# A change to a kernel

A Trainium2 kernel in Tile. Each change is traced through the code before it is run; then its result is given, and at the end why.

## The inputs

From the reference program:

~~~python
kernel_name = 'mk_perceiver_d2_seqx_r2_80a6e5'
~~~

The reference program's inputs, by name, type and shape:

~~~text
x: float32 [8, 64, 512]
ctx_1024: float32 [8, 1601, 512]
L0_xattn_Wq: float32 [512, 512]
L0_xattn_bq: float32 [512]
L0_xattn_Wk: float32 [512, 512]
L0_xattn_bk: float32 [512]
L0_xattn_Wv: float32 [512, 512]
L0_xattn_bv: float32 [512]
L0_xattn_Wo: float32 [512, 512]
L0_xattn_bo: float32 [512]
L0_attn_W_qkva: float32 [1536, 512]
L0_attn_gamma: float32 [512]
L0_ffn_router_w: float32 [512, 8]
L0_ffn_router_b: float32 [8]
L0_ffn_expert_w: float32 [8, 512, 512]
L0_ffn_expert_b: float32 [8, 512]
L1_xattn_Wk: float32 [512, 512]
L1_xattn_Wv: float32 [512, 512]
L1_xattn_bv: float32 [512]
L1_xattn_Wq: float32 [512, 512]
L1_xattn_bq: float32 [512]
L1_xattn_Wo: float32 [512, 512]
L1_xattn_bo: float32 [512]
L1_attn_Wq: float32 [512, 512]
L1_attn_bq: float32 [512]
L1_attn_Wl: float32 [512, 128]
L1_attn_bl: float32 [128]
L1_attn_Wk: float32 [128, 512]
L1_attn_bk: float32 [512]
L1_attn_Wv: float32 [128, 512]
L1_attn_bv: float32 [512]
L1_attn_Wo: float32 [512, 512]
L1_attn_bo: float32 [512]
L1_ffn_in_proj_w: float32 [1536, 512]
L1_ffn_in_proj_b: float32 [1536]
L1_ffn_out_proj_w: float32 [512, 512]
L1_ffn_out_proj_b: float32 [512]
L1_ffn_ln1_g: float32 [512]
L1_ffn_ln1_b: float32 [512]
L1_ffn_ln2_g: float32 [512]
L1_ffn_ln2_b: float32 [512]
L1_ffn_wg: float32 [512, 8]
L1_ffn_w1: float32 [8, 512, 2048]
L1_ffn_b1: float32 [8, 2048]
L1_ffn_w2: float32 [8, 2048, 512]
L1_ffn_b2: float32 [8, 512]
~~~

## The kernel

This version passes the check below. Parts that the changes do not touch are left out, as marked.

~~~python
from contextlib import ExitStack
import concourse.bass as bass
import concourse.tile as tile
from concourse import mybir
from concourse.bass import ts
from concourse.masks import make_identity
from concourse._compat import with_exitstack
F32 = mybir.dt.float32
AF = mybir.ActivationFunctionType
ALU = mybir.AluOpType
AX = mybir.AxisListType
PSUM = bass.MemoryType.PSUM
B, S, D = 8, 64, 512
NT = 4
DC = 4
# ... lines 16 to 19 left out
CH = [(0, 512), (512, 512), (1024, 512), (1536, 65)]
KC = [(0, 384), (384, 384), (768, 384), (1152, 449)]
SB = [(i * 128, min(128, SK - i * 128)) for i in range(13)]
COLS = {}
# ... lines 24 to 36 left out
def perceiver_kernel(ctx: ExitStack, tc: tile.TileContext, a: dict, out: bass.AP):
# ... lines 38 to 43 left out
    def name(s):
        count[0] += 1
        return f"{s}_{count[0]}"
    def ps(tag, shape=(128, 512), bufs=None):
        n = name(tag)
        return pools["psum"].tile(list(shape), F32, tag=tag, name=n, bufs=bufs)
    def sm(shape, tag, bufs=None):
# ... lines 51 to 61 left out
    def load_w(pool, tag, src, bufs=None):
# ... lines 63 to 75 left out
    def layer_norm(dst, src, g=None, b=None):
# ... lines 77 to 82 left out
        nc.vector.tensor_scalar(dst, src, mv[:, 0:1], rs, ALU.subtract, ALU.mult)
# ... lines 84 to 86 left out
    def transpose_rows(dst, src, scale=None, permute=False):
        for c in range(DC):
            p = ps("pt")
            for t in range(NT):
                nc.tensor.transpose(p[:, ts(t, 128)], src[:, t, ts(c, 128)], ident)
            if permute:
                nc.vector.tensor_copy(
                    dst[:, c, :].rearrange("p (n l) -> p l n", l=B),
                    p.rearrange("p (l n) -> p l n", l=B),
# ... lines 96 to 106 left out
    def linear_T(dst, w, xT, bias=None, boff=0, off0=0):
        for e in range(DC):
            p = ps("pp")
# ... lines 110 to 118 left out
    def evac_max(s, c, n, p, mx, i):
        nc.vector.tensor_scalar(
            s[:, c : c + n], p[:, :n], 1.0, None, ALU.mult, ALU.max, accum_out=mx[:, i : i + 1]
        )
    def softmax_exp(s, mx, scale):
        m = sm([128, 1], "sx_m")
        nc.vector.reduce_max(m, mx, axis=AX.X)
# ... lines 126 to 128 left out
        nc.scalar.activation(s, s, AF.Exp, bias=nm, scale=scale, accum_out=rs)
# ... lines 130 to 132 left out
    def transpose_probs(dst, s):
        for g in range(4):
            blocks = SB[4 * g : 4 * g + 4]
            p = ps("pt")
            for i, (s0, n) in enumerate(blocks):
# ... lines 138 to 154 left out
    def route(logits, iota, n=NT, oh=None, gate=None):
# ... lines 156 to 161 left out
        nc.vector.tensor_scalar(oh, d, 0.0, -float(E), ALU.is_equal, ALU.mult)
# ... lines 163 to 172 left out
    def transpose_small(dst, src):
        p = ps("pt")
# ... lines 175 to 178 left out
    def mm(p, w, m, start=True, stop=True, share=1.0):
        nc.tensor.matmul(p, w, m, start=start, stop=stop)
        n = m.free_size()
        clock[0] += share * max(2 * 0.85 * n, 230.0)
# ... lines 183 to 186 left out
        at = None
        def set(self, later=0.0):
            self.at = clock[0] + later
    def interleave(threads):
# ... lines 191 to 195 left out
        while live:
# ... lines 197 to 200 left out
            try:
                w = next(r[2])
# ... lines 203 to 208 left out
    def scan_norm(t, xn):
# ... lines 210 to 216 left out
        nc.gpsimd.tensor_scalar(nrm, mv[:, 1:2], rs, rs, ALU.mult, ALU.mult)
        nc.gpsimd.tensor_scalar(nrm, nrm, float(D), 1e-24, ALU.mult, ALU.max)
        nc.gpsimd.tensor_tensor(nrm, nrm, half[:, 0:1], ALU.pow)
        nc.gpsimd.tensor_scalar(nrm, nrm, rs, float(D) ** 0.5, ALU.mult, ALU.mult)
        nc.vector.tensor_scalar(xn, x[:, t, :], mv[:, 0:1], nrm, ALU.subtract, ALU.mult)
    def scan_tile(t, w, tile_, bank):
        xn = tile_("xn")
        p = bank()
# ... lines 225 to 232 left out
        def proj(i):
            p = bank()
# ... lines 235 to 245 left out
        nc.vector.tensor_tensor_scan(y, g, proj(1), 0.0, ALU.mult, ALU.add)
# ... lines 247 to 249 left out
        p = bank()
# ... lines 251 to 253 left out
    def fold(w, v, dst, turned, bank):
        for d in range(DC):
            p = bank()
# ... lines 257 to 264 left out
        for i in range(DC):
            for h in range(2):
                p = bank()[:, :256]
# ... lines 268 to 279 left out
    with ExitStack() as st:
        pools["psum"] = st.enter_context(tc.tile_pool(name="psum0", bufs=1, space=PSUM))
        xp = st.enter_context(tc.tile_pool(name="xp", bufs=1))
# ... lines 283 to 286 left out
        kT, kTt = {}, {}
# ... lines 288 to 292 left out
        qbds = [xp.tile([128, DC, 128], F32, tag=f"qbd{i}", name=f"qbd{i}") for i in range(2)]
        W = {}
        dbk = xp.tile([128, 2], F32, tag="dbk", name="dbk")
        def bank(*shape):
            return ps("bk", shape or (128, 512), 7)
# ... lines 298 to 302 left out
        def load_unit(b, u, between=None):
            A = {}
            for i, j in ((0, 0), (0, 1), (1, 0), (1, 1)):
                t = piece()
                k0 = 512 * u + 256 * i
                nc.sync.dma_start(
                    t, a["ctxT"][b, 256 * j : 256 * j + 256, k0 : k0 + 256].rearrange("(c p) s -> p c s", p=128)
                )
                A[i, j] = t
                if between:
                    between.pop(0)()
            S = [piece() for _ in range(4)]
            nc.gpsimd.tensor_add(S[0], A[1, 0], A[1, 1])
            nc.gpsimd.tensor_sub(S[1], S[0], A[0, 0])
            nc.gpsimd.tensor_sub(S[2], A[0, 0], A[1, 0])
            nc.gpsimd.tensor_sub(S[3], A[0, 1], S[1])
            pc[b, u] = (A[0, 0], A[0, 1], S[3], A[1, 1], S[0], S[1], S[2])
# ... lines 320 to 353 left out
        def run(steps):
            for _ in steps:
                pass
        def temp():
            return kvq.tile([128, 512], F32, tag="tm", name=name("tm"), bufs=3)
        def project_k(b, u):
            o = kvp.tile([128, DC, 512], F32, tag="kT", name=name("kT"), bufs=4)
            kT[b, u] = o
            A, Wk = pc[b, u], W["k"]
            def mm(i):
                p = bank()
                for e in range(2):
                    for d in range(2):
                        nc.tensor.matmul(
                            p[:, ts(e, 256)], Wk[i][:, d, ts(e, 128)], A[i][:, d, :], start=(d == 0), stop=(d == 1)
                        )
                return p
            def first(p):
                t = temp()
                for e in range(2):
                    nc.scalar.activation(
                        t[:, ts(e, 256)], p[:, ts(e, 256)], AF.Identity, bias=col("L0_xattn_bk", e)
                    )
                return t
            def mid(p, s, more):
                t = temp()
                if more:
                    for e in range(2):
                        nc.vector.scalar_tensor_tensor(
                            t[:, ts(e, 256)], p[:, ts(e, 256)], dbk[:, e : e + 1], s[:, ts(e, 256)], ALU.add, ALU.add
                        )
                else:
                    nc.vector.tensor_add(t, p, s)
                return t
            def put(i, j, p, s):
                nc.vector.tensor_add(
                    o[:, 2 * j : 2 * j + 2, ts(i, 256)], p.rearrange("p (e s) -> p e s", e=2),
                    s.rearrange("p (e s) -> p e s", e=2),
                )
            return winograd(mm, first, mid, put)
        def project_v(b, u):
            o = [kvq.tile([128, 2, D], F32, tag="vU", name=name("vU"), bufs=10) for _ in range(2)]
            for i in range(2):
                vU[b, u, i] = o[i]
            A, Wv = pc[b, u], W["v"]
            def mm(i):
                p = bank()
                for k in range(2):
                    for d in range(2):
                        nc.tensor.matmul(
                            p[:, ts(k, 256)], A[i][:, d, ts(k, 128)], Wv[i][:, d, :], start=(d == 0), stop=(d == 1)
                        )
                return p
            def first(p):
                t = temp()
                nc.scalar.copy(t, p)
                return t
            def mid(p, s, more):
                t = temp()
                nc.vector.tensor_add(t, p, s)
                return t
            def put(i, j, p, s):
                nc.vector.tensor_add(
                    o[i][:, :, ts(j, 256)], p.rearrange("p (k e) -> p k e", k=2), s.rearrange("p (k e) -> p k e", k=2)
                )
            return winograd(mm, first, mid, put)
        def tail_k(pr):
            o = kvq.tile([128, DC, 2, 65], F32, tag="kTt", name=name("kTt"), bufs=2)
            kTt[pr] = o
            for e in range(DC):
                p = bank()
                for d in range(DC):
                    nc.tensor.matmul(
                        p[:, :130], wk[:, d, ts(e, 128)], tails[pr][:, d].rearrange("p h s -> p (h s)"),
                        start=(d == 0), stop=(d == 3),
                    )
                nc.scalar.activation(
                    o[:, e].rearrange("p h s -> p (h s)"), p[:, :130], AF.Identity, bias=col("L0_xattn_bk", e)
                )
        def tails_v(pr):
            ct = tails[pr]
            done = []
            for e0 in (0, 2):
                p = bank()
                for e in range(2):
                    for d in range(DC):
                        nc.tensor.matmul(
                            p[:, ts(e, 130)], wv[:, d, ts(e0 + e, 128)], ct[:, d].rearrange("p h s -> p (h s)"),
                            start=(d == 0), stop=(d == 3),
                        )
                done.append((e0, p))
            for e0, p in done:
                nc.scalar.copy(ct[:, e0 : e0 + 2].rearrange("p e h s -> p (e h s)"), p[:, :260])
        def tail_v(b):
            v = kvq.tile([128, D], F32, tag="vT", name=name("vT"), bufs=2)
            vT[b] = v
            p = bank()
            for e in range(DC):
                nc.tensor.transpose(p[:65, ts(e, 128)], tails[b // 2][:, e, b % 2, :], ident)
            nc.vector.tensor_copy(v[:65, :], p[:65, :])
        def queries(b):
            q = qbds[b % 2]
            for h in range(4):
# ... lines 457 to 481 stand in the diff
            nc.vector.tensor_scalar_mul(nm, m, -scale)
            rs = sm([128, 2], "sx_rs")
            for i in range(2):
                nc.scalar.activation(s[i], s[i], AF.Exp, bias=nm[:, i : i + 1], scale=scale, accum_out=rs[:, i : i + 1])
            out[ec] = s, rs
        def values(b, k, e):
            if k == 12:
                return vT[b][:65, e : e + 64]
            return vU[b, k // 4, k % 4 // 2][:, k % 2, e : e + 64]
        def attend(b, ec, s, rs, pa, rq):
# ... lines 492 to 503 stand in the diff
                else:
                    nc.vector.tensor_copy(o, v)
                return pT
            def weigh(g, pT):
                kts = SB[2 * g : 2 * g + 2]
                n = kts[0][1]
                for j in range(len(kts)):
                    k = 2 * g + j
                    for i in range(2):
                        mm(
                            pa[64 * i : 64 * i + 64, ec, :], values(b, k, 128 * ec + 64 * i),
# ... lines 515 to 527 stand in the diff
                    old, due = due, [(g, turn(g)) for g in gs]
                    yield 0.6 * COPY
                    for g, pT in old:
                        weigh(g, pT)
                    yield 0.0
                yield 0.3 * COPY
                weigh(*due[0])
            rr = sm([128, 2], "sx_rr")
            nc.vector.reciprocal(rr, rs)
            r0 = 64 * (b % 2)
            for h in range(2):
                nc.vector.tensor_copy(
                    rq[r0 : r0 + 64, 4 * ec : 4 * ec + 4].rearrange("p (i h) -> p i h", h=2)[:, :, h],
                    rr[64 * h : 64 * h + 64, :],
                )
        def keep(b, pa, oU):
            for h in range(4):
                o = oU[32 * h : 32 * h + 32, :, ts(b % 2, 64)]
                v = pa[32 * h : 32 * h + 32, :, ts(h % 2, 64)]
                if h % 2:
                    nc.scalar.copy(o, v)
                else:
                    nc.vector.tensor_copy(o, v)
        def project_o(t, oU, rq):
            wo = []
            for e in range(DC):
                w = piece().rearrange("p a b -> p (a b)") if t < NT - 1 else last_wo[e]
                if t < NT - 1:
                    nc.sync.dma_start(w, a["L0_xattn_Wo"][ts(e, 128), :])
                wo.append(w)
            p = bank()
            for e in range(DC):
                flip(p[:, ts(e, 128)], oU[:, e, :])
            o = xq.tile([128, D], F32, tag="oX", name=name("o"), bufs=2)
            nc.vector.tensor_mul(
                o.rearrange("p (h d) -> p h d", h=16), p.rearrange("p (h d) -> p h d", h=16),
                rq.unsqueeze(2).to_broadcast([128, 16, 32]),
            )
            yield COPY
            p = bank()
            for e in range(DC):
                flip(p[:, ts(e, 128)], o[:, ts(e, 128)])
            oT = xq.tile([128, DC, 128], F32, tag="oX", name=name("oT"), bufs=2)
            for e in range(DC):
                nc.vector.tensor_scalar_add(oT[:, e, :], p[:, ts(e, 128)], col("L0_xattn_bv", e))
            yield COPY
            p = bank()
            for e in range(DC):
                mm(p, oT[:, e, :], wo[e], e == 0, e == 3)
            nc.vector.tensor_add(x[:, t, :], x[:, t, :], p)
        with tc.tile_pool(name="qp", bufs=1) as qp:
            load_kv("k", wk, 0)
            load_unit(0, 0, [lambda: load_kv("k", wk, 1)] + 3 * [lambda: None])
            for h in range(2):
                load_kv("v", wv, h)
            nc.sync.dma_start(x, a["x"].rearrange("(t p) d -> p t d", p=128))
            wq = load_w(qp, "wq", a["L0_xattn_Wq"])
            load_unit(0, 1)
            bo = load_row(qp, "L0_xattn_bo")
            load_tail(0)
            for q in qbds:
                nc.gpsimd.memset(q, 0.0)
            xn = qp.tile([128, NT, D], F32, tag="xn", name="xn")
            xnT = qp.tile([128, DC, D], F32, tag="xnT", name="xnT")
            combine("k", wk)
            nc.vector.tensor_sub(dbk, col2("L0_xattn_bk", 2), col2("L0_xattn_bk", 0))
            run(project_k(0, 0))
            combine("v", wv)
            run(project_v(0, 0))
            for t in range(NT):
                layer_norm(xn[:, t, :], x[:, t, :])
                nc.gpsimd.tensor_add(x[:, t, :], x[:, t, :], bo)
            for c in range(DC):
                p = bank()
                for t in range(NT):
                    nc.tensor.transpose(p[:, ts(t, 128)], xn[:, t, ts(c, 128)], ident)
                if c % 2:
                    nc.scalar.copy(xnT[:, c, :], p)
                else:
                    nc.vector.tensor_copy(xnT[:, c, :], p)
            for e in range(DC):
                p = bank()
                mm_T(p, [wq[:, c, :] for c in range(DC)], e * 128, xnT)
                nc.scalar.activation(qT[:, e, :], p, AF.Identity, bias=col("L0_xattn_bq", e))
        xq = st.enter_context(tc.tile_pool(name="xq", bufs=1))
        queries(0)
        run(project_k(0, 1))
        tail_k(0)
        run(project_v(0, 1))
        load_unit(0, 2)
        run(project_k(0, 2))
        got = {}
# ... lines 620 to 636 stand in the diff
        for b in range(B):
            if b == 1:
                zero = sm([128, 64], "zero", 1)
                nc.gpsimd.memset(zero, 0.0)
                for s in range(SLOTS):
                    nc.sync.dma_start(
                        xsd[ts(s, 128), :].rearrange("p (r c) -> p r c", c=64), zero.unsqueeze(1).to_broadcast([128, 8, 64])
                    )
            if b == B - 1:
                for i in (2, 1, 0, 3):
                    for c in range(0, DC, 2):
                        if i in (1, 2):
                            w = [piece().rearrange("p a b -> p (a b)") for _ in range(2)]
                        else:
                            w = kvq.tile([128, 2, D], F32, tag="vU", name=name("wl"), bufs=10)
                            w = [w[:, 0, :], w[:, 1, :]]
                        for k in range(2):
                            src = a["L0_xattn_Wo"] if i == 3 else a["L0_attn_W_qkva"][:, ts(i, D)]
                            nc.sync.dma_start(w[k], src[ts(c + k, 128), :])
                        (last_wo if i == 3 else w_scan[i]).extend(w)
                c3 = piece().rearrange("p a b -> p (a b)")
                nc.sync.dma_start(c3[:, :384], a["cst"][:, CTRI : CTRI + 384])
                tri0, ones0, iota0 = [c3[:, ts(i, 128)] for i in range(3)]
                nc.vector.tensor_mul(c3[:, 384:], iota0, ident)
                line = sm([128, 1], "sl_line", 1)
                nc.vector.reduce_sum(line, c3[:, 384:], axis=AX.X)
                steps = sm([128, NT], "sl_steps", 1)
                nc.vector.tensor_scalar_mul(steps, iota0[:, :NT], 128.0)
                rw0 = sm([128, DC, E], "rw0", 1)
                nc.sync.dma_start(rw0, a["L0_ffn_router_w"].rearrange("(p c) e -> p c e", c=DC))
                rb0 = sm([128, E], "rb0", 1)
                nc.sync.dma_start(rb0, a["L0_ffn_router_b"].partition_broadcast(128))
            if b % 2 == 0:
                oU = xq.tile([128, DC, 128], F32, tag="oX", name=name("oU"), bufs=2)
                rq = sm([128, 16], "rq")
            if b == B - 1:
                break
# ... lines 674 to 712 stand in the diff
            nc.vector.bn_stats(st_, x[:, t, :])
            mv = sm([128, 2], "ln_mv")
            nc.vector.bn_aggr(mv, st_)
            rs = sm([128, 1], "ln_rs")
            rsqrt(rs, mv[:, 1:2])
            nc.vector.tensor_scalar(
                xr.rearrange("p (c q) -> p c q", c=DC), x[:, t, :].rearrange("p (q c) -> p c q", c=DC),
                mv[:, 0:1], rs, ALU.subtract, ALU.mult,
            )
            yield NORM
            p = bank()
            for c in range(DC):
                flip(p[:, ts(c, 128)], xr[:, ts(c, 128)])
            nc.scalar.copy(xT, p)
            yield COPY
            p = bank()
            for c in range(DC):
                mm(p[:, :E], xT[:, ts(c, 128)], rw0[:, c, :], c == 0, c == 3)
            lg = sm([128, 1, E], "lg0", 2)
            nc.vector.tensor_add(lg[:, 0, :], p[:, :E], rb0)
            route(lg, iota0, 1, ohs[:, t : t + 1, :], gates[:, t : t + 1])
            nc.vector.tensor_scalar_mul(wgt[:, t, :], ohs[:, t, :], gates[:, t : t + 1])
            yield 2500.0
            routes[t].set()
        routes = [Event() for _ in range(NT)]
        ready = [Event() for _ in range(DC)]
        turned = [Event() for _ in range(DC)]
        xr = []
        def scan_route(t, bank, start=None):
            tiles = [free[t][:, i, :] for i in range(4)]
            if start:
                yield start
            else:
                scan_norm(t, tiles[0])
                yield NORM + 600.0
            xr.append(tiles[3])
            places = dict(xn=tiles[0], xnT=tiles[1], g=tiles[2], y=tiles[0])
            yield from scan_tile(t, w_scan, places.pop, bank)
            yield from route_tile(t, tiles[3], tiles[1], bank)
        def last_scores():
# ... lines 753 to 759 stand in the diff
            pa = ps("pa", (128, DC, 128))
            for ec in range(DC):
                if ec:
                    yield ready[ec]
                yield from attend(B - 1, ec, *last[ec], pa, rq)
                turned[ec].set()
            keep(B - 1, pa, oU)
            yield 1.5 * COPY
            yield from project_o(NT - 1, oU, rq)
            yield from scan_route(NT - 1, bank)
        def places():
            for t in (0, 1, 2, 3):
                yield routes[t]
            rank, total = bank()[:, : NT * E].rearrange("p (t e) -> p t e", e=E), bank()[:, :E]
            for t in range(NT):
                mm(rank[:, t:, :], tri0 if t == 0 else ones0, ohs[:, : NT - t, :] if t else ohs, t == 0, t == NT - 1)
            for t in range(NT):
                mm(total, ones0, ohs[:, t, :], t == 0, t == NT - 1)
            work = xq.tile([128, D], F32, tag="oX", name="work", bufs=2)
            full = work[:, : E * NT].rearrange("p (e k) -> p e k", e=E)
            nc.vector.tensor_tensor(
                full, total.unsqueeze(2).to_broadcast([128, E, NT]), steps.unsqueeze(1).to_broadcast([128, E, NT]), ALU.is_gt
            )
            used, upto = work[:, 32:40], work[:, 40:48]
            nc.vector.reduce_sum(used, full, axis=AX.X)
            nc.vector.tensor_tensor_scan(upto, ones0[:, :E], used, 0.0, ALU.mult, ALU.add)
            nc.vector.tensor_sub(used, upto, used)
            place = work[:, 64:96].rearrange("p (t e) -> p t e", e=E)
            nc.vector.scalar_tensor_tensor(
                place, used.unsqueeze(1).to_broadcast([128, NT, E]), 128.0, rank, ALU.mult, ALU.add
            )
            nc.vector.tensor_mul(place, place, ohs)
            pos = work[:, 96 : 96 + NT]
            nc.vector.reduce_sum(pos, place, axis=AX.X)
            nc.vector.tensor_copy(posi, pos)
            scatters = []
            for t in range(NT):
                i = nc.gpsimd.indirect_dma_start(
                    xsd, bass.IndirectOffsetOnAxis(ap=posi[:, t : t + 1], axis=0), free[t][:, 3, :], None
                )
                for other in scatters:
                    tc.declare_no_dep(i.ins, other.ins, reason="no two tokens have the same place")
                scatters.append(i)
            past = work[:, 128 : 128 + SLOTS * E].rearrange("p (s e) -> p s e", e=E)
            nc.vector.tensor_tensor(
                past, upto.unsqueeze(1).to_broadcast([128, SLOTS, E]),
                iota0[:, :SLOTS].unsqueeze(2).to_broadcast([128, SLOTS, E]), ALU.is_le,
            )
            whose = work[:, 256 : 256 + SLOTS]
            nc.vector.reduce_sum(whose, past, axis=AX.X)
            nc.vector.tensor_scalar(whose, whose, float(E - 1), 128.0, ALU.min, ALU.mult)
            nc.vector.tensor_scalar(wrow, whose, line, None, ALU.add)
        wqk = big("wqk", tag="one")
        wqk_b = sm([128, DC], "wqk_b", 1)
        def key_tile(nm, src=None):
            t = kvp.tile([128, DC, 512], F32, tag="kT", name=name(nm), bufs=4)
            if src is not None:
                nc.sync.dma_start(t, src.rearrange("(c p) e -> p c e", p=128))
            return t
        w_q = key_tile("wq1", a["L1_xattn_Wq"])
        def fold_qk():
            yield ready[3]
            w_k, turned_ = key_tile("wk1", a["L1_xattn_Wk"]), key_tile("wqT")
            yield 5000.0
            yield from fold([w_q[:, c, :] for c in range(DC)], [w_k[:, c, :] for c in range(DC)], wqk, turned_, bank)
            p = bank()
            for e in range(DC):
                for d in range(DC):
                    mm(p[:, e : e + 1], w_k[:, d, ts(e, 128)], col("L1_xattn_bq", d), d == 0, d == 3)
            nc.vector.tensor_copy(wqk_b, p[:, :DC])
        for t in range(NT - 1):
            scan_norm(t, free[t][:, 0, :])
        interleave(
            [(0, last_scores()), (1, last_tile()), (2, places()), (9, fold_qk())]
            + [(3 + t, scan_route(t, bank, turned[t + 1])) for t in range(NT - 1)]
# ... lines 835 to 837 left out
    wp = [ctx.enter_context(tc.tile_pool(name=f"wp{n}", bufs=n, reuse_waits="tile")) for n in (4, 10)]
    rings = [wp[1]] * 10 + [wp[0]] * 4
    def ring_tile():
        r = rings.pop(0)
        rings.append(r)
# ... lines 843 to 860 left out
    def row(nm, pool=None, bufs=3):
        r = (pool or md).tile([128, D], F32, tag="row", name=name("row"), bufs=bufs)
# ... lines 863 to 880 left out
    def add_cols(dst, p, nm, k=0):
        c0 = COLS[nm][0] + k
        nc.vector.tensor_add(
            chunks(dst), chunks(p), cols[:, c0 : c0 + DC].unsqueeze(2).to_broadcast([128, DC, 128])
# ... lines 885 to 887 left out
    def flip_tile(v):
        p = ps("pt")
# ... lines 890 to 892 left out
    x_in = [Event() for _ in range(NT)]
    q_in = [Event() for _ in range(NT)]
    s_in = [Event() for _ in range(NT)]
    x_mid = [Event() for _ in range(NT)]
    x_out = [Event() for _ in range(NT)]
    xns, probs1 = {}, {}
    def slots():
# ... lines 900 to 909 left out
        def turn(s):
            xsT[s] = t2("xsT")
            nc.scalar.copy(xsT[s], flip_tile(xs[s]))
# ... lines 913 to 919 left out
        for s in range(2):
            turn(s)
            yield 0.0
        for s in range(SLOTS):
            p = ps("pp")
# ... lines 925 to 933 left out
            if s + 2 < SLOTS:
                turn(s + 2)
# ... lines 936 to 938 left out
        gs = [t2("g") for _ in range(NT)]
        for t in range(NT):
            nc.gpsimd.indirect_dma_start(gs[t], None, ysd, bass.IndirectOffsetOnAxis(ap=posi[:, t : t + 1], axis=0))
        for t in range(NT):
            nc.vector.scalar_tensor_tensor(x[:, t, :], gs[t], gates[:, t : t + 1], x[:, t, :], ALU.mult, ALU.add)
# ... lines 944 to 951 left out
    def fold_vo():
        turned = big("wvT")
        wn["vo"] = big("wvo")
        yield from fold(wn["v"], wn["o"], wn["vo"], turned, lambda: ps("pp"))
        folded.set(COPY)
        p = ps("pa")
# ... lines 958 to 961 left out
    def expert_bias():
        p = ps("pa")
# ... lines 964 to 967 left out
        for t in range(NT):
            p = ps("pa")
# ... lines 970 to 973 left out
    def queries1(t):
# ... lines 975 to 977 left out
        if t == 0:
            qkT.append(big("qkT"))
        yield COPY
        p = ps("pp")
# ... lines 982 to 990 left out
    def context(bp, c):
        kts = []
        for h in range(2):
# ... lines 994 to 1000 left out
            kts.append(k)
        return kts
    def scores1(bp):
        yield q_in[bp]
        s = ml.tile([128, SK], F32, tag="s", name=name("s"))
        mx = sm([128, 4], "mx")
        for c, (c0, n) in enumerate(CH):
            if clock[0] < held[0]:
                yield held[0] - clock[0]
            p = ps("psc")
            if c < 3:
                kts = sooner.pop((bp, c)) if (bp, c) in sooner else context(bp, c)
            else:
                kt = ml.tile([128, 2, DC, n], F32, tag="ct", name=name("ct"))
                for h in range(2):
                    nc.sync.dma_start(
                        kt[:, h], a["ctxT"][2 * bp + h, :, c0 : c0 + n].rearrange("(c p) s -> p c s", p=128)
                    )
                kts = [[kt[:, h, d, :] for d in range(DC)] for h in range(2)]
            for d in range(DC):
                for h in range(2):
                    mm(
                        p[64 * h : 64 * h + 64, :n], kt_q(bp, d, h), kts[h][d],
                        d == 0, d == 3, 0.5,
                    )
            evac_max(s, c0, n, p, mx, c)
# ... lines 1027 to 1030 left out
        probs1[bp] = s, softmax_exp(s, mx, scale)
# ... lines 1032 to 1035 left out
    def latent_weights():
# ... lines 1037 to 1051 left out
        nc.vector.tensor_scalar(m16, m16, -1.0, 1e30, ALU.add, ALU.mult)
# ... lines 1053 to 1057 left out
    def attend1(bp):
# ... lines 1059 to 1064 left out
        acc = ps("pa")
        def load(c):
            c0, n = CH[c]
            if c < 3:
                cts = []
                for h in range(2):
                    k = []
                    for j in range(2):
                        ct = ring_tile()
                        c1 = c0 + 256 * j
                        nc.sync.dma_start(ct, a["ctx"][2 * bp + h, c1 : c1 + 256, :].rearrange("(k p) d -> p k d", p=128))
                        k += split(ct)
                    cts.append(k)
                return cts
            ct = ring_tile()
            for h in range(2):
                nc.sync.dma_start(ct[:n, h, :], a["ctx"][2 * bp + h, c0:, :])
            return [[ct[:, h, :]] for h in range(2)]
        def turn(c):
            blocks = SB[4 * c : 4 * c + 4]
            r = blocks[0][1]
            p = ps("pt")
            for i, (s0, _) in enumerate(blocks):
                flip(p[:r, ts(i, 128)], s[:, s0 : s0 + r])
            pT = t1("pT")
            w = len(blocks) * 128
            if c % 2:
                nc.scalar.copy(pT[:r, :w], p[:r, :w])
            else:
                nc.vector.tensor_copy(pT[:r, :w], p[:r, :w])
            return pT
        nxt = turn(0)
        yield COPY
        for c in range(4):
            pT, cts = nxt, load(c)
            if c < 3:
                nxt = turn(c + 1)
            r = SB[4 * c][1]
            for i in range(len(SB[4 * c : 4 * c + 4])):
                for h in range(2):
                    mm(
                        acc[64 * h : 64 * h + 64, :], pT[:r, 128 * i + 64 * h : 128 * i + 64 * h + 64], cts[h][i][:r],
# ... lines 1107 to 1117 left out
        p = ps("pp")
# ... lines 1119 to 1126 left out
    def latent(t):
# ... lines 1128 to 1132 left out
        p = ps("pp")
# ... lines 1134 to 1137 left out
        p = ps("pp")
# ... lines 1139 to 1141 left out
        p = ps("pp")
        proj_tile(p, [lw["kv"][:, 0, :]], ltT)
        kT = t2("kT")
        add_cols(kT, p, "L1_attn_bk")
        p = ps("pp")
# ... lines 1147 to 1150 left out
        banks = [ps("psc") for _ in range(2)]
        for e in range(DC):
            for b in range(2):
                for h in range(4):
                    r = slice(32 * h, 32 * h + 32)
                    k = slice(128 * e + 64 * b, 128 * e + 64 * b + 64)
                    o = 64 * (h % 2)
                    mm(banks[h // 2][o : o + 64, k], qT[r, k], kT[r, k], share=0.5)
        held[0] = clock[0] + 3.2 * COPY
        pbs, pTs = [], []
        for i in range(2):
# ... lines 1162 to 1172 left out
            pbs.append(pb)
        yield SMALL
        for i in range(2):
            p = flip_tile(pbs[i])
            pT = t2("pT")
            if i:
                nc.scalar.copy(pT, p)
            else:
                nc.vector.tensor_copy(pT, p)
            pTs.append(pT)
            yield 1.6 * COPY
        banks = [ps("pp") for _ in range(2)]
        for i in range(2):
            for e in range(DC):
                for b in range(2):
                    r = slice(64 * b, 64 * b + 64)
                    mm(
                        banks[b][64 * i : 64 * i + 64, ts(e, 128)], vr[r, 128 * e + 64 * i : 128 * e + 64 * i + 64],
                        pTs[i][r, ts(e, 128)], share=0.5,
                    )
        oT = t2("oT")
        for b in range(2):
            for h in range(4):
                r = slice(32 * h, 32 * h + 32)
# ... lines 1197 to 1203 left out
        p = ps("pp")
# ... lines 1205 to 1212 left out
        if t == NT - 1:
            latents.close()
            wp.append(ctx.enter_context(tc.tile_pool(name="wp2", bufs=14, reuse_waits="tile")))
# ... lines 1216 to 1236 left out
    x_t = [Event() for _ in range(3)]
    def group(v, g):
        return v.rearrange("p (l n) -> p l n", l=B)[:, :, 16 * g : 16 * g + 16]
    def part(v, c0, c1):
        return v.rearrange("p (g m) -> p g m", g=4)[:, :, c0:c1]
    def mha():
# ... lines 1243 to 1247 left out
        for k, (c0, c1) in enumerate(SPAN):
            if k:
                yield x_t[k]
            for i in range(2):
                if k == 0 and i == 1:
                    yield crossed
                    dst.append(big("kT"))
                m = c1 - c0
                es = 1 if m < 64 else 2
                for e0 in range(0, DC, 4 // es):
                    p = ps("pp")
                    for e in range(e0, e0 + 4 // es):
                        o = p[:, ts(e - e0, 4 * m)].rearrange("p (g m) -> p g m", g=4)
                        for c in range(DC):
                            mm(o, w[i][c][:, ts(e, 128)], part(mh["x"][:, c, :], c0, c1), c == 0, c == 3)
                    b0 = COLS["L1_ffn_in_proj_b"][0] + 4 * i + e0
                    n = 4 // es
                    nc.vector.tensor_add(
                        dst[i][:, e0 : e0 + n, :].rearrange("p e (g m) -> p e g m", g=4)[:, :, :, c0:c1],
# ... lines 1267 to 1271 left out
        def value(g):
            p = ps("pp")
# ... lines 1274 to 1277 left out
            vr.append(v)
        oT = big("oT")
        pbs = []
        def score(g):
            p = ps("psc")
# ... lines 1283 to 1295 left out
            pbs.append(pb)
        def turn(g):
            pT = t2("pT")
            nc.scalar.copy(pT, flip_tile(pbs[g]))
            return pT
        def weigh(g, pT):
            p = ps("pa")
            for h in range(4):
                mm(p[:, ts(h, 128)], vr[g][:, ts(h, 128)], pT[:, ts(h, 128)])
            for h in range(4):
                nc.scalar.activation(
                    group(oT[:, h, :], g), p[:, ts(h, 128)].rearrange("p (l n) -> p l n", l=B),
                    AF.Identity, bias=col("L1_ffn_in_proj_b", 8 + h),
                )
# ... lines 1310 to 1314 left out
        pT0 = turn(0)
        score(3)
        value(2)
        pT1 = turn(1)
        weigh(0, pT0)
        value(3)
        pT2 = turn(2)
        weigh(1, pT1)
        pT3 = turn(3)
        weigh(2, pT2)
        weigh(3, pT3)
        mh["o"], mh["wo"] = oT, wo
    biased, asked, folded = [Event() for _ in range(3)]
# ... lines 1328 to 1348 left out
    def affine_norm(dst, src, g, b, tmp=None):
# ... lines 1350 to 1356 left out
        nc.vector.scalar_tensor_tensor(tmp, src, mv[:, 0:1], g, ALU.subtract, ALU.mult)
        return lambda: nc.vector.scalar_tensor_tensor(dst, tmp, rs, b, ALU.mult, ALU.add)
# ... lines 1359 to 1361 left out
    def out_rows(t):
        p = ps("pp")
# ... lines 1364 to 1373 left out
    def logits(t):
        if t in (0, NT - 1):
            plg[t] = ps("pa", (128, NT, 16, E))
# ... lines 1377 to 1382 left out
    for step in (
        (out_rows, 0), (out_rows, 1), (out_rows, 2), (turn_rows, 0), (out_rows, 3), (turn_rows, 1), (logits, 0),
        (turn_rows, 2), (logits, 1), (logits, 2), (turn_rows, 3), (logits, 3),
    ):
        step[0](step[1])
    tri, ones = cst[:, CTRI : CTRI + 128], cst[:, CONE : CONE + 128]
    oh, gate, slot = sm([128, NT, E], "rt_oh4", 1), sm([128, NT], "rt_g4", 1), sm([128, NT], "slot", 1)
    def places(t0, t1):
# ... lines 1391 to 1395 left out
        p = ps("pa", (128, k, n, E))
# ... lines 1397 to 1410 left out
        nc.vector.tensor_scalar(over, loc, float(CAP), 1e4, ALU.is_ge, ALU.mult)
        s = slot[:, t0:t1]
        nc.vector.tensor_scalar(s, idx, float(E), float(CAP), ALU.add, ALU.mult)
# ... lines 1414 to 1417 left out
    halves = [slice(0, 64), slice(64, 128)]
# ... lines 1419 to 1426 left out
    def dispatch2(q, t0=0, t1=NT):
        p = ps("pp")
# ... lines 1429 to 1448 left out
    def first2(q, j):
# ... lines 1450 to 1452 left out
        p = ps("psc")
# ... lines 1454 to 1469 left out
    def second2(q, j):
        if j == 0:
            pys[q] = ps("pa")
# ... lines 1473 to 1480 left out
    def combine2(q, t):
        p = ps(("pp", "pt")[t % 2])
        mm(p, dT[:, q, ts(t, 128)], yes[q])
        nc.vector.scalar_tensor_tensor(y1[:, t, :], p, gate[:, t : t + 1], y1[:, t, :], ALU.mult, ALU.add)
# ... lines 1485 to 1493 left out
    sums = []
    for q in range(E // 2):
# ... lines 1496 to 1516 left out
        if q == E // 2 - 1:
            for t in range(NT):
                p = ps(("pp", "pt")[t % 2])
                mm(p, ident, y1[:, t, :], True, False)
                sums.append(p)
# ... lines 1522 to 1533 left out
def _constants():
# ... lines 1535 to 1537 left out
    c[:, CMASK : CMASK + 128] = np.where(i[:, None] // B == i[None, :] // B, 0.0, -1e30)
# ... lines 1539 to 1542 left out
def kernel(**inputs):
    import numpy as np
    import concourse.bacc as bacc
    from concourse.bass_utils import run_bass_kernel_spmd
    inp = {k: np.asarray(v) for k, v in inputs.items()}
    host = {
        "x": np.ascontiguousarray(inp["x"].reshape(B * S, D)),
# ... lines 1550 to 1566 left out
    o = nc.dram_tensor("out_0_dram", (B * S, D), F32, kind="ExternalOutput").ap()
# ... lines 1568 to 1570 left out
    return r.results[0]["out_0_dram"].reshape(B, S, D)
~~~

## The check

Each version is built for the chip and then run in the instruction-level simulator with its race detector on. The run must end, and the outputs must be finite and agree with the reference within bounds. A version can fail by a data race, a semaphore race, a deadlock, NaN or inf, wrong values, a read of memory that it has not written, or a refusal by the build. The simulator fills memory that was never written with NaN and refuses most reads of bytes that still belong to an earlier tile. Tile gives a tile its slot at its first write; tiles of one tag take their slots in the order in which the code first writes them, while other ready work may be reordered; a deadlock over slots is found when the kernel is built.

## Change 1, to the kernel above

~~~diff
--- before.py
+++ after.py
@@ -457,25 +457,36 @@
                 nc.gpsimd.tensor_copy(
                     q[32 * h : 32 * h + 32, :, ts(h % 2, 64)], qT[32 * h : 32 * h + 32, :, ts(b, 64)]
                 )
-        def scores(b, ec, out):
+        def evacuate(pieces, s, mx):
+            for i, c0, n, p in pieces:
+                nc.vector.tensor_scalar(
+                    s[i][:, c0 : c0 + n], p, 1.0, None, ALU.mult, ALU.max,
+                    accum_out=mx[:, i, c0 // 512 : c0 // 512 + 1],
+                )
+            pieces.clear()
+        def scores(b, ec, out, pause=False):
             s = [xq.tile([128, SK], F32, tag="s", name=name("s"), bufs=4) for _ in range(2)]
             mx = sm([128, 2, 4], "mx")
-            for c in (0, 2):
-                pieces = []
-                for c0, n in CH[c : c + 2]:
-                    k = kT[b, c0 // 512] if n == 512 else kTt[b // 2]
-                    for i in range(2):
-                        p = bank()
-                        r = slice(64 * i, 64 * i + 64)
-                        mm(p[:, :n], qbds[b % 2][r, ec, :], k[r, ec, :] if n == 512 else k[r, ec, b % 2, :], share=0.5)
-                        pieces.append((i, c0, n, p))
-                for i, c0, n, p in pieces:
-                    nc.vector.tensor_scalar(
-                        s[i][:, c0 : c0 + n], p[:, :n], 1.0, None, ALU.mult, ALU.max,
-                        accum_out=mx[:, i, c0 // 512 : c0 // 512 + 1],
-                    )
-                if c == 0:
+            pieces, shared = [], []
+            def piece_of(i, c):
+                c0, n = CH[c]
+                k = kT[b, c0 // 512] if n == 512 else kTt[b // 2]
+                if n == 512:
+                    p = bank()
+                else:
+                    if not shared:
+                        shared.append(bank())
+                    p = shared[0][:, ts(i, n)]
+                r = slice(64 * i, 64 * i + 64)
+                mm(p, qbds[b % 2][r, ec, :], k[r, ec, :] if n == 512 else k[r, ec, b % 2, :], share=0.5)
+                pieces.append((i, c0, n, p))
+            for group_ in (((0, 0), (1, 0), (0, 1), (1, 1)), ((0, 2), (1, 3), (1, 2), (0, 3))):
+                for i, c in group_:
+                    piece_of(i, c)
+                if pause and group_[0][1] == 0:
+                    evacuate(pieces, s, mx)
                     yield 2500.0
+            evacuate(pieces, s, mx)
             m = sm([128, 2], "sx_m")
             nc.vector.reduce_max(m, mx, axis=AX.X)
             nm = sm([128, 2], "sx_nm")
@@ -492,12 +503,15 @@
             def turn(g):
                 kts = SB[2 * g : 2 * g + 2]
                 n = kts[0][1]
-                pT = xq.tile([128, 2, 2, 128], F32, tag="pT", name=name("pT"), bufs=6)
+                if g == 6:
+                    pT = s[0][:, :256].rearrange("p (k i q) -> p k i q", k=1, i=2)
+                else:
+                    pT = xq.tile([128, 2, 2, 128], F32, tag="pT", name=name("pT"), bufs=6)
                 p = bank(128, 2, 2, 128)
                 for k, (s0, _) in enumerate(kts):
                     for i in range(2):
                         flip(p[:n, k, i, :], s[i][:, s0 : s0 + n])
-                o = pT[:n, : len(kts)].rearrange("p k i q -> p (k i q)")
+                o = (s[0][:n, :256] if g == 6 else pT[:n, : len(kts)].rearrange("p k i q -> p (k i q)"))
                 v = p[:n, : len(kts)].rearrange("p k i q -> p (k i q)")
                 if g % 2:
                     nc.scalar.copy(o, v)
@@ -515,13 +529,12 @@
                             pT[:n, j, i, :], k == 0, k == 12, 0.5,
                         )
             if b < B - 1:
-                for gs in (range(4), range(4, 7)):
-                    due = [(g, turn(g)) for g in gs]
-                    yield
-                    for g, pT in due:
-                        weigh(g, pT)
-                    if gs[0] == 0:
-                        yield
+                due = [(g, turn(g)) for g in range(4)]
+                yield
+                due += [(g, turn(g)) for g in range(4, 7)]
+                yield
+                for g, pT in due:
+                    weigh(g, pT)
             else:
                 due = []
                 for gs in ((0, 1), (2, 3), (4, 5), (6,)):
@@ -620,17 +633,17 @@
         run(scores(0, 0, got))
         tails_v(0)
         tail_v(0)
-        run(project_v(0, 2))
         oU = rq = None
         def products(b):
-            yield from project_k(b, 0)
-            yield from project_v(b, 0)
-            load_unit(b, 1)
-            yield from project_v(b, 1)
-            yield from project_k(b, 1)
-            load_unit(b, 2)
-            yield from project_k(b, 2)
-            yield from project_v(b, 2)
+            if b < B:
+                load_unit(b, 0)
+                yield from project_k(b, 0)
+                yield from project_v(b, 0)
+                load_unit(b, 1)
+                yield from project_v(b, 1)
+                yield from project_k(b, 1)
+                load_unit(b, 2)
+                yield from project_k(b, 2)
         ctx.enter_context(tc.manual_schedule(engines={mybir.EngineType.PE}))
         ahead = iter(())
         last_wo, w_scan = [], [[], [], []]
@@ -674,39 +687,38 @@
             queries(b + 1)
             if b % 2:
                 load_tail((b + 1) // 2)
-            load_unit(b + 1, 0)
-            fill = products(b + 1)
             def project(n):
                 for _ in range(n):
+                    next(fill)
+            for i, _ in enumerate(project_v(b, 2)):
+                if i > 1:
                     next(ahead, None)
-                    next(fill)
+            run(ahead)
+            fill = products(b + 1)
             pa = ps("pa", (128, DC, 128))
-            for ec, (na, nb, nc_, nd) in enumerate(((2, 3, 2, 3), (2, 3, 2, 3), (1, 3, 2, 3), (2, 3, 3, 5))):
+            for ec, (na, nb, nc_) in enumerate(((0, 1, 1), (6, 1, 2), (6, 2, 2), (8, 3, 3))):
                 att = attend(b, ec, *got.pop(ec), pa, rq)
-                sc = scores(b, ec + 1, got) if ec < 3 else scores(b + 1, 0, got)
+                project(na)
                 next(att)
-                project(na)
                 if ec == 2:
                     if b % 2:
                         tail_k((b + 1) // 2)
                     else:
                         tail_v(b + 1)
-                for step in (sc, att) if ec == 2 else (att, sc):
-                    next(step)
                 project(nb)
                 next(att)
                 project(nc_)
                 if ec == 3 and b % 2:
                     tails_v((b + 1) // 2)
                 run(att)
-                run(sc)
-                if ec == 3:
-                    keep(b, pa, oU)
-                    if b % 2:
-                        tail_v(b + 1)
-                        ahead = project_o(b // 2, oU, rq)
-                project(nd)
+                run(scores(b, ec + 1, got) if ec < 3 else scores(b + 1, 0, got))
+            keep(b, pa, oU)
+            if b % 2:
+                tail_v(b + 1)
+                ahead = project_o(b // 2, oU, rq)
             run(fill)
+        run(project_v(B - 1, 2))
+        run(ahead)
         free = [big("free") for _ in range(NT)]
         def route_tile(t, xr, xT, bank):
             st_ = sm([128, 6], "ln_st")
@@ -753,7 +765,7 @@
             for ec in range(1, DC):
                 if ec > 1:
                     yield turned[ec - 2]
-                yield from scores(B - 1, ec, last)
+                yield from scores(B - 1, ec, last, True)
                 ready[ec].set(4500.0)
         last = got
         def last_tile():
~~~

### Trace

1. Inventory of the diff.
- `scores`: new `evacuate`; the 65-wide chunk of both heads shares one "bk" bank, columns 0:65 and 65:130; new `pause`; all pieces are evacuated at the end unless `pause` is set.
- `attend`/`turn`: g == 6 uses `s[0][:, :256]` instead of a "pT" slot; for b < 7 all seven turns precede the weighs.
- `products`: `load_unit(b, 0)` moves in, `project_v(b, 2)` moves out to the next batch's start.
- Main loop: new counts, `scores` run whole, `ahead` run alongside `project_v(b, 2)`; one `project_v(B - 1, 2)` after the loop.
- `last_scores` passes `True`.

2. Bank count of `scores` without pause. The first group takes 4 banks. The second takes (0,2), the shared one at (1,3), and (1,2); (0,3) reuses the shared one. That makes 7, and "bk" has 7 slots; "pa" is the eighth bank. All 7 are first written before `evacuate(pieces, s, mx)`, whose reads wait only on matmuls already issued. The question is whether an older bank can still be open. `turn` copies its bank at once; `tail_k`, `tails_v` and `tail_v` empty theirs before returning; `project_o` reads each `p` before its yield. `winograd` is left out, so whether it yields with a full bank cannot be read. Its callbacks `first`, `mid` and `put` each receive `p` directly, but the exact fit stays a risk.

3. Shared bank, contents. Each piece is a single matmul with start and stop true. By the Trainium skill's PSUM page, the second start clears bits over the bank, not data, so columns 65:130 of head 1 survive the start of (0,3). No accumulation is open there. The output is 128 partitions by 65 columns, and `p[:, ts(1, 65)]` ends at column 130, inside 512.

4. Shared bank, writers. Head 1 uses rows 64:128 of the array, head 0 rows 0:64, and both write all four quadrants of the bank. The skill states that two different row tiles writing one bank × quadrant at once collide, and Tile gives TensorE only queue order. Issue order is (0,2), (1,3), (1,2), (0,3). (1,2) occupies the same rows as (1,3), so it streams behind (1,3); (0,3) sits on the rows of (0,2), which streams 512 columns against 65 for (1,3). The TensorE page says matmuls start and complete in program order. So (0,3) starts after (1,2) has started and after (0,2) has streamed. The writes are separated by that order, though no semaphore separates them; a strict row-tile check could still object.

5. Evacuation operands. For (0,2), `p` is the full [128,512]; for chunk 3 it is [128,65], and `s[i][:, 1536:1601]` matches. `mx[:, i, 0..3]` is written for i = 0 and 1, all eight columns, before `reduce_max`. The VectorE reads of the shared bank are traced after (0,3), so Tile makes them wait on both writes.

6. `turn(6)`. `SB[12]` is (1536, 65). `s[0][:, :256]` as k=1, i=2 gives q=128. Columns 0:256 were read by `turn(0)` (blocks 0 and 1), earlier in both branches, including `(0, 1)` first for b = 7. Tile tracks the write after read. `o` is [65,256], `v` is `p[:65, :1]` flattened to 256, and 6 % 2 == 0 sends it to VectorE, both sides starting at partition 0. `weigh` reads `pT[:65, 0, i, :]`, all written. The block read at 1536 does not overlap it.

7. "pT" slots. Seven turns precede any weigh; g 0 to 5 take the 6 slots, g 6 takes none. The next attend's first turn waits for `weigh(0)`, already issued. "s" has 4 slots: `run(att)` finishes before the next `scores`, and in the last batch `turned[ec - 2]` gates the third pair.

8. Product counts. Sums are 2, 9, 10, 14, together 35 = 5 × 7. The old sums 10+10+9+13 = 42 = 6 × 7, and the old code needed `k2` by call 37, so seven yields per projection is consistent. By the end of ec 2, call 21, k0, v0 and v1 are through. k1 begins in ec 3, after `scores(b, 3)` has run, so its "kT" slot (4 in all: three of b plus k0) can free. k2 ends at call 35, immediately before `scores(b + 1, 0)`. If `winograd` did work after its last yield, that `scores` would read part of kT too early; the old code had two calls of slack. The body is hidden; nothing printed shows such work.

9. "vU", 10 slots. During batch b: six of b plus four of b+1. `project_v(b, 2)` is traced after all attends of b−1. At b = 7: four tiles of units 0 and 1, four "wl" tiles, then two for `project_v(7, 2)`: 10 exactly, with batch 6's six released. No wait is circular.

10. "piece" slots, count hidden. `ahead` starts at i = 2 of `project_v(b, 2)`, so eight pieces of unit (b,2) plus four `wo` are wanted. The old code wanted eight of unit (b+1,2) plus four during its last product: the same 12. At b = 7 nine pieces are requested ahead of `project_v(7, 2)`, 17 in all. If there are fewer slots, those DMAs wait for `project_v(7, 2)`, whose matmuls come next on PE and need none of them; other engines' ready work may move ahead of `c3`'s users.

11. `ahead` and "oX". `project_o` has two yields; three calls at i = 2, 3, 4 finish it, and `run(ahead)` covers the rest. oU, o, oT, then the next oU at `keep`: each needs only an earlier tile's readers. `vU[b, 2, i]` is set before `weigh` reaches k = 8. `project_v(0, 2)`, removed from the prologue, is supplied at b = 0, and unit (0,2) was loaded before.

12. Last phase. `pause` evacuates four banks before yielding, then three more, so other threads do not meet seven held banks. `attend` yields numbers in that branch as before.

13. Weighing. No certain fault is found. The riskiest access is the shared bank written from two row tiles, held apart by the order `((0, 2), (1, 3), (1, 2), (0, 3))`; next come the seven-of-seven banks and the exact 35, both resting on a `winograd` that evacuates before each yield. A pass is forecast; a failure would most likely be a slot deadlock or a bank conflict.

Verdict before the run: it passes the check (chance of passing: 75 in 100).

### Result

The version failed with a data race.

~~~text
PsumBankConflict: PSUM bank conflict (core 0): PE WRITE(bk_131_557) and the earlier PE WRITE(bk_131_557) both use PSUM bank 4, partitions 0-31, and nothing orders them: the earlier instruction is PE instruction #194 and engine PE is only synchronized with PE instructions through #188. PSUM collision: two Tensor Engine matmuls from different row tiles (stationary operands at SBUF partitions 64 and 0, tiling mode 64x128) write the same PSUM bank quadrant (partitions 0-127 and 0-127) without ordering. The PE array runs different row tiles of one tiling mode concurrently; on trn2 this is NRT error 1004 (PSUM_COLLISION) at 4 or more fp32 columns per matmul and silently wrong sums at 1-2 columns.
Prior Instruction I-558 :  PE Matmult out=[dt.float32@bk_131_557_set+65:[[512, 128], [1, 65]]] in=[dt.float32@kTt_85_404_set+33280:[[520, 64], [1, 65]], dt.float32@qbd0_100_set+32768:[[512, 64], [1, 128]]] start_tensor_calc=True stop_tensor_calc=True tile_size=(64, 128) tile_position=(64, 0) 
Current Instruction I-561 :  PE Matmult out=[dt.float32@bk_131_557_set:[[512, 128], [1, 65]]] in=[dt.float32@kTt_85_404_set:[[520, 64], [1, 65]], dt.float32@qbd0_100_set:[[512, 64], [1, 128]]] start_tensor_calc=True stop_tensor_calc=True tile_size=(64, 128) tile_position=(0, 0)  update:S[PE_49]++1
~~~

## Trying a fix

The message sets I-558, from row tile (64, 0) into columns 65 onward of `bk_131_557`, against the later I-561, from row tile (0, 0) into its columns 0:65. These are pieces (1, 3) and (0, 3), which `shared.append(bank())` puts into one bank. Both cover partitions 0-127. I-558 is PE instruction #194, while PE is synchronized only through #188. Step 4 saw the clash but took issue order for a separation; row tiles run concurrently, so disjoint columns and (1, 2) between them order nothing. A repair must give each head's tail piece its own bank. That makes eight banks for seven slots, so the first four must be evacuated before the second group. A wait between the two writes would also serve, but would make PE wait mid-group for an evacuation. No other printed line of the change shares a bank between row tiles.

~~~diff
--- before.py
+++ after.py
@@ -468,14 +468,9 @@
             s = [xq.tile([128, SK], F32, tag="s", name=name("s"), bufs=4) for _ in range(2)]
             mx = sm([128, 2, 4], "mx")
-            pieces, shared = [], []
+            pieces = []
             def piece_of(i, c):
                 c0, n = CH[c]
                 k = kT[b, c0 // 512] if n == 512 else kTt[b // 2]
-                if n == 512:
-                    p = bank()
-                else:
-                    if not shared:
-                        shared.append(bank())
-                    p = shared[0][:, ts(i, n)]
+                p = bank()[:, :n]
                 r = slice(64 * i, 64 * i + 64)
                 mm(p, qbds[b % 2][r, ec, :], k[r, ec, :] if n == 512 else k[r, ec, b % 2, :], share=0.5)
@@ -484,8 +479,7 @@
                 for i, c in group_:
                     piece_of(i, c)
+                evacuate(pieces, s, mx)
                 if pause and group_[0][1] == 0:
-                    evacuate(pieces, s, mx)
                     yield 2500.0
-            evacuate(pieces, s, mx)
             m = sm([128, 2], "sx_m")
             nc.vector.reduce_max(m, mx, axis=AX.X)
~~~

Each piece now has its own bank, so no bank holds writes from two row tiles. Group one takes four slots; the eighth bank reuses one whose evacuation is already traced, as in the kernel before the change, so a slot deadlock is unlikely. All eight `mx` columns are still written before `reduce_max`. The remaining risk is a fault hidden behind this early stop, chiefly the exact 35 product calls resting on the left-out `winograd`. A pass is more likely. Chance of passing: 80 in 100.

The patched version passed the check.

The run bears out the cause and shows no second fault behind it; the patched version was not run on a chip. The patch cures the fault. It gives up the shared bank and the late evacuation of the first group. Three statements of the try are too strong. "A repair must give each head's tail piece its own bank" leaves out the wait that the try itself names afterwards. That wait need not be for an evacuation: a wait of the later matmul on the earlier one's completion is enough, and the patched group also waits for an evacuation, because eight banks share seven slots. The third is "the first four must be evacuated before the second group". Freeing one slot before the eighth bank's first write is enough, so evacuating one first-group piece before `(0, 3)` was another place to mend.

## Why change 1 failed

The deciding rule is on the Trainium skill's PSUM page: different row tiles may not write the same 32-partition quadrant of one bank at once, and software must synchronize them. Before the change each score piece had its own `p = bank()`, and a slot was reused only after the VectorE read that evacuated it.

On a chip, unsynchronized overlap at 4 or more fp32 columns per matmul gives error 1004. Whether these two overlap, with 512-column matmuls issued around them, is not run and not settled.

The trace in hindsight. Step 4 found the exact pair, stated the hazard and then set it aside: "The writes are separated by that order, though no semaphore separates them". It counted matmul program order, plus the 512 columns of (0,2), as ordering across row tiles, although it records that Tile gives TensorE "only queue order". No engine reads the shared bank between `piece_of(1, 3)` and `piece_of(0, 3)`; the only `evacuate` of that group comes after both. So nothing in the printed code supplies a wait between the two writes.

Step 13 repeats the error with "held apart by the order". It ranked this access first among the risks and named a bank conflict as a likely failure, yet still forecast a pass. The counts in steps 2, 8, 9 and 10 recount correctly: seven "bk" banks, 35 against 42 calls, ten "vU" tiles, seventeen pieces. The slot deadlock that step 13 named beside the bank conflict was not what the run reported, and the patched version passed with the 35 calls unchanged.

To carry over. When a change packs outputs of matmuls from different row tiles, that is, with different stationary start partitions in one tiling mode, into the same quadrant of one PSUM bank, look for a semaphore-backed dependency between the writes, such as a read by another engine; neither disjoint columns nor TensorE issue order suffices.
